# A change to a kernel

A Trainium2 kernel in Tile. Each change is traced through the code before it is run; then its result is given, and at the end why.

## The inputs

From the reference program:

~~~python
kernel_name = 'mk_conv_seq_d2_conv_nchw64_00641c'
def setup_inputs(seed: int = 0):
    np.random.seed(seed)
    _w = jnp.asarray
    def _rec_inputs():
        import jax
        import jax.numpy as jnp
        _gk = jax.random.key(seed)
        x = -0.0005207 + 1.001 * jax.random.normal(jax.random.fold_in(_gk, 1), (8, 64, 64, 64), jnp.float32)
        return x
    x = _rec_inputs()
    def _L0_conv_setup():
        import jax, jax.numpy as jnp
        import numpy as np
        B, C, H, W = (8, 64, 64, 64)
        C8 = C // 8
        key = jax.random.key(seed)
        ks = jax.random.split(key, 4)
        x = jax.random.normal(ks[0], (B, C, H, W), dtype=jnp.float32)
        Wf = jax.random.normal(ks[1], (C8, C), dtype=jnp.float32) * (1.0 / np.sqrt(C))
        Wg = jax.random.normal(ks[2], (C8, C), dtype=jnp.float32) * (1.0 / np.sqrt(C))
        Wh = jax.random.normal(ks[3], (C, C), dtype=jnp.float32) * (1.0 / np.sqrt(C))
        bf = jnp.zeros((C8,), dtype=jnp.float32)
        bg = jnp.zeros((C8,), dtype=jnp.float32)
        bh = jnp.zeros((C,), dtype=jnp.float32)
        return {'x': x, 'Wf': Wf, 'bf': bf, 'Wg': Wg, 'bg': bg, 'Wh': Wh, 'bh': bh}
    _L0_conv_all = _L0_conv_setup()
    _L0_conv_in = {k: v for k, v in _L0_conv_all.items() if k in ('Wf', 'bf', 'Wg', 'bg', 'Wh', 'bh', )}
    del _L0_conv_all
    def _L1_conv_setup():
        import jax, jax.numpy as jnp
        import numpy as np
        GROUPS = 8
        EPS = 1e-05
        def group_norm(x, gamma, beta):
            b, c, h, w = x.shape
            xg = x.reshape(b, GROUPS, c // GROUPS, h, w)
            mu = jnp.mean(xg, axis=(2, 3, 4), keepdims=True)
            var = jnp.mean((xg - mu) ** 2, axis=(2, 3, 4), keepdims=True)
            xn = ((xg - mu) * jax.lax.rsqrt(var + EPS)).reshape(b, c, h, w)
            return xn * gamma[None, :, None, None] + beta[None, :, None, None]
        key = jax.random.key(seed)
        ks = jax.random.split(key, 4)
        b, c, h, w = (4, 64, 64, 64)
        x = jax.random.normal(ks[0], (b, c, h, w), dtype=jnp.float32)
        gamma = jnp.ones((c,), dtype=jnp.float32)
        beta = jnp.zeros((c,), dtype=jnp.float32)
        w_qkv = jax.random.normal(ks[1], (3 * c, c), dtype=jnp.float32) * (1.0 / np.sqrt(c))
        b_qkv = jnp.zeros((3 * c,), dtype=jnp.float32)
        w_proj = jax.random.normal(ks[2], (c, c), dtype=jnp.float32) * (1.0 / np.sqrt(c))
        b_proj = jnp.zeros((c,), dtype=jnp.float32)
        return {'x': x, 'gamma': gamma, 'beta': beta, 'w_qkv': w_qkv, 'b_qkv': b_qkv, 'w_proj': w_proj, 'b_proj': b_proj}
    _L1_conv_all = _L1_conv_setup()
    _L1_conv_in = {k: v for k, v in _L1_conv_all.items() if k in ('gamma', 'beta', 'w_qkv', 'b_qkv', 'w_proj', 'b_proj', )}
    del _L1_conv_all
    return {
        "x": x,
        "L0_conv_Wf": _L0_conv_in["Wf"],
        "L0_conv_bf": _L0_conv_in["bf"],
        "L0_conv_Wg": _L0_conv_in["Wg"],
        "L0_conv_bg": _L0_conv_in["bg"],
        "L0_conv_Wh": _L0_conv_in["Wh"],
        "L0_conv_bh": _L0_conv_in["bh"],
        "L1_conv_gamma": _L1_conv_in["gamma"],
        "L1_conv_beta": _L1_conv_in["beta"],
        "L1_conv_w_qkv": _L1_conv_in["w_qkv"],
        "L1_conv_b_qkv": _L1_conv_in["b_qkv"],
        "L1_conv_w_proj": _L1_conv_in["w_proj"],
        "L1_conv_b_proj": _L1_conv_in["b_proj"],
    }
~~~

## The kernel

This version passes the check below. Parts that the changes do not touch are left out, as marked.

~~~python
from contextlib import ExitStack
import concourse.bass as bass
import concourse.tile as tile
from concourse import mybir
from concourse.bass import ds, ts
from concourse.masks import make_identity
from concourse._compat import with_exitstack
F32 = mybir.dt.float32
F32R = mybir.dt.float32r
I32 = mybir.dt.int32
AF = mybir.ActivationFunctionType
ALU = mybir.AluOpType
AX = mybir.AxisListType
PSUM = bass.MemoryType.PSUM
GROUPS = 8
EPS = 1e-5
CW = 512
P = 128
SUM_MIN = 1e-10
SUM_MAX = 1e18
def column(src):
    return src.rearrange("(c o) -> c o", o=1)
# ... lines 23 to 40 left out
):
    nc = tc.nc
    args = (x, WfT, bf, WgT, bg, WhT, bh, gamma, beta, WqkvT, bqkv, WpT, bp, out)
    flag = ctx.enter_context(tc.tile_pool(name="flag", bufs=1))
    n_bad = flag.tile([1, 1], I32, name="n_bad")
    fast_path(tc, n_bad, *args)
    reg = nc.values_load(n_bad[0:1, 0:1], min_val=0, max_val=2 * P)
    with tc.If(reg > 0):
        general_path(tc, *args)
@with_exitstack
def fast_path(
    ctx, tc, n_bad, x, WfT, bf, WgT, bg, WhT, bh, gamma, beta, WqkvT, bqkv, WpT, bp, out
):
    nc = tc.nc
    B, C, N = x.shape
    C8 = WfT.shape[1]
    NH = N // 2
    NC = NH // CW
    NT = NH // P
    TPC = CW // P
    GS = C // GROUPS
    const = ctx.enter_context(tc.tile_pool(name="const", bufs=1))
    xpool = ctx.enter_context(tc.tile_pool(name="xpool", bufs=3))
    proj = ctx.enter_context(tc.tile_pool(name="proj", bufs=1))
    ppool = ctx.enter_context(tc.tile_pool(name="ppool", bufs=6))
    work = ctx.enter_context(tc.tile_pool(name="work", bufs=2))
    small = ctx.enter_context(tc.tile_pool(name="small", bufs=2))
    dram = ctx.enter_context(tc.tile_pool(name="dram", bufs=1, space=bass.MemoryType.DRAM))
    psum = ctx.enter_context(tc.tile_pool(name="psum", bufs=1, space=PSUM))
    banks = psum.tile([P, 8, CW], F32, name="banks")
    pairs = [banks[:, 2 * k + 1 : 2 * k + 3, :] for k in range(3)]
    outer = (0, 7)
    turn = 0
    lent = None
    def pair():
        nonlocal turn
        if lent is not None:
            return pairs[lent]
        turn += 1
        return pairs[turn % 3]
    made_last = {}
    def in_order(made, engine="tensor"):
        if engine in made_last:
            tc.add_manual_dep(
                made.ins,
                made_last[engine].name,
                mybir.DependencyInfo(mybir.DependencyClass.NoSync, mybir.DependencyReason.DATA),
                reason="order",
            )
        made_last[engine] = made.ins
    class InOrder:
        def __getattr__(self, name):
            def made(*args, **kwargs):
                in_order(getattr(nc.vector, name)(*args, **kwargs), "vector")
            return made
    vector = InOrder()
    def matmul(*args, **kwargs):
        in_order(nc.tensor.matmul(*args, **kwargs))
    x_tiles = {}
    def load_x(b, cuts=(0, 2, 4)):
        t = xpool.tile([P, NH], F32, tag="x", name=f"x_{b}")
        for i, j in zip(cuts, cuts[1:]):
            for h in range(2):
                nc.sync.dma_start(
                    t[ts(h, C), i * CW : j * CW], x[b, :, h * NH + i * CW : h * NH + j * CW]
                )
        x_tiles[b] = t
    def both(name, src):
        t = const.tile([P, 1], F32, name=name)
        for h in range(2):
            nc.gpsimd.dma_start(t[ts(h, C), :], column(src))
        return t
    def twice(name, src):
        t = const.tile([P, C], F32, name=name)
        for h in range(2):
            nc.gpsimd.dma_start(t[ts(h, C), :], src)
        return t
    w1 = const.tile([P, 2, C8], F32, name="w1")
    for i, (w, queue) in enumerate(((WfT, nc.scalar), (WgT, nc.sync))):
        for h in range(2):
            queue.dma_start(w1[ts(h, C), i, :], w)
    load_x(0, (0, 1, 2, 4))
    wh = const.tile([P, C], F32, name="wh")
    for h in range(2):
        nc.scalar.dma_start(wh[ts(h, C), :], WhT)
    bias2 = const.tile([P, 2], F32, name="bias2")
    for i, bias in enumerate((bf, bg)):
        nc.gpsimd.dma_start(
            bias2[:, i : i + 1], bias.unsqueeze(0).broadcast_to([P // C8, C8])
        )
    bits = const.tile([P, 3], I32, name="bits")
# ... lines 132 to 138 left out
    lowmask2 = const.tile([P, 2], F32, name="lowmask2")
    masked = nc.vector.tensor_scalar(lowmask2, low, -1.0 / C8, None, op0=ALU.mult).ins
    direct = const.tile([P, 2, P], F32, name="direct")
    with tc.issue_after(masked):
# ... lines 143 to 151 left out
        wfg = const.tile([P, 2, 4, C8], F32, name="wfg")
        nc.vector.tensor_copy(wfg, w1.unsqueeze(2).broadcast_to([P, 2, 4, C8]))
    wfg = wfg.rearrange("p i s c -> p (i s c)")
    fgb_low = const.tile([P, 2], F32, name="fgb_low")
# ... lines 156 to 162 left out
    ident = const.tile([P, P], F32, name="ident")
    make_identity(nc, ident)
    ones = const.tile([P, C], F32, name="ones")
    nc.vector.memset(ones, 1.0)
    gavg = const.tile([P, 2, GROUPS, GS], F32, name="gavg")
# ... lines 168 to 180 left out
    QP = 2 * CW // P
    stash = const.tile([P, (2 * B * NC - 1) * QP], F32, name="stash")
    recips = [dram.tile([P, QP], F32, name=f"recips_{i}") for i in range(2 * B * NC)]
    k1 = {}
    def layer1_constants():
        wqk = const.tile([P, 2, C], F32, name="wqk")
# ... lines 187 to 191 left out
        wv = const.tile([C, C], F32, name="wv")
        nc.gpsimd.dma_start(wv, WqkvT[:, 2 * C : 3 * C])
        qkb = const.tile([P, 2], F32, name="qkb")
# ... lines 195 to 203 left out
        wvt = const.tile([C, 2, C], F32, name="wvt")
        wvp = const.tile([P, C], F32, name="wvp")
        more = const.tile([P, 3], F32, name="more")
        k1.update(wqk=wqk, qkb=qkb, gam=gam, pb=pb, wvp=wvp)
        def transposed():
            t0 = pair()
            in_order(nc.tensor.transpose(t0[:C, 0, 0:C], wv, ident[0:C, 0:C]))
            for h in range(2):
                nc.scalar.copy(wvt[:, h, :], t0[:C, 0, 0:C])
        def product():
            t1 = pair()
            matmul(
                t1[:, 0, 0:C], wvt.rearrange("m h c -> m (h c)"), wp[0:C, :],
                start=True, stop=True,
            )
            nc.scalar.copy(wvp, t1[:, 0, 0:C])
        def biases():
            t2 = pair()
            for h in range(2):
                rows = ts(h, C)
                for i in range(2):
                    matmul(
                        t2[rows, h, i : i + 1], wqk[rows, i ^ h, :], bet[rows, :],
                        start=True, stop=True,
                    )
                matmul(t2[rows, h, 2:3], wvp[rows, :], bet[rows, :], start=True, stop=False)
                matmul(t2[rows, h, 2:3], wp[rows, :], vb[rows, :], start=False, stop=True)
            for h in range(2):
                nc.scalar.copy(more[ts(h, C), :], t2[ts(h, C), h, 0:3])
            nc.vector.tensor_add(qkb, more[:, 0:2], qkb)
            nc.vector.tensor_add(pb, more[:, 2:3], pb)
        return [transposed, product, biases]
    class Attention:
        def __init__(self, b):
            self.b, self.name = b, f"l{self.kind}_{b}"
        def own(self, dtype):
            self.vt = proj.tile([P, 2, NT, C], F32, tag="v1", bufs=2, name=f"v1_{self.name}")
            return proj.tile([P, 3, NH], dtype, tag="kq", bufs=2, name=f"kq_{self.name}")
        def values(self, src, w, c):
            ps = pair()
            for t in range(TPC):
                for m in range(2):
                    for h in range(2):
                        matmul(
                            ps[ts(m, C), h, ts(t, C)], src[ts(h, C), ds(t * P + m * C, C)],
                            w[ts(h, C), :], start=True, stop=True,
                        )
            first_ = self.kind == self.b == c == 0
            copy = vector.tensor_copy if lent is None or first_ else nc.scalar.copy
            copy(
                self.vt[:, :, ts(c, TPC), :],
                ps[:, :, 0 : TPC * C].rearrange("k p (t c) -> k p t c", c=C),
            )
        def finish(self, acc, esum, c, index):
            n = f"{self.name}_{c}"
            raw = work.tile([P, CW], F32, tag="raw", bufs=4, name=f"raw_{n}")
            self.total(raw, acc)
            zt = small.tile([P, QP], F32, tag="zt", bufs=4, name=f"zt_{n}")
            width = CW // 2
            vector.tensor_add(esum[:, 0], esum[:, 0], esum[:, 1])
            r = None
            def sums(spare):
                if spare is not None:
                    z = banks[:, spare, :]
                else:
                    z = pair()[:, 0, :]
                zs = work.tile([P, width], F32, tag="zs", name=f"zs_{n}")
                for h in range(2):
                    for i in range(2):
                        row = 32 * (2 * h + i)
                        matmul(
                            z[row : row + 32, 0:width], ones[:, 0:32], esum[:, 0, h, ts(i, width)],
                            start=True, stop=True, tile_position=(0, row),
                        )
                nc.scalar.copy(zs, z[:, 0:width])
                for h in range(2):
                    for i in range(2):
                        row = 32 * (2 * h + i)
                        nc.sync.dma_start(zt[row : row + 32, :], zs[row : row + 1, :])
            def broadcast():
                nonlocal r
                r = work.tile([P, CW], F32, tag="r", name=f"r_{n}")
            def reciprocals():
                rt = stash[:, ts(index, QP)]
                vector.reciprocal(rt, zt)
                broadcast()
                dealt = recips[index]
                nc.sync.dma_start(dealt, rt)
                for h in range(2):
                    row = dealt[ts(h, C), :].rearrange("p e -> (p e)")
                    nc.sync.dma_start(r[ts(h, C), :], row.partition_broadcast(C))
            def result():
                vector.tensor_mul(raw, raw, r)
                self.residual(raw, c)
            return sums, reciprocals, result
        def end(self, acc, esum, e, t):
            c = NC - 1
            total = esum[:, 0]
            for part in (esum[:, 1], e[:, 0], e[:, 1]):
                vector.tensor_add(total, total, part)
            z, laid = pair()[:, 0, 0:QP], pair()[:, 0, :]
            parts = [(h, k) for h in range(2) for k in range(TPC)]
            for p in range(2):
                self.weigh(acc, e[:, p], t, p, False, p == 1, slice(0, CW))
            for i, (h, k) in enumerate(parts):
                matmul(
                    z[:, i : i + 1], total[:, h, ts(k, P)], ones[:, 0:1], start=True, stop=True
                )
            raw = work.tile([P, CW], F32, tag="raw", bufs=4, name="raw_end")
            self.total(raw, acc)
            rt = small.tile([P, QP], F32, tag="zt", bufs=4, name="rt")
            vector.reciprocal(rt, z)
            diag = work.tile([P, QP, P], F32, tag="full", bufs=1, name="diag")
            for h in range(2):
                vector.tensor_mul(
                    diag[:, ts(h, TPC), :],
                    ident.unsqueeze(1).broadcast_to([P, TPC, P]),
                    rt[:, ts(h, TPC)].unsqueeze(2).broadcast_to([P, TPC, P]),
                )
                matmul(
                    laid[ts(h, C), :], ones, diag[:, ts(h, TPC), :].rearrange("q k n -> q (k n)"),
                    start=True, stop=True,
                )
            bounds(rt, 1)
            for i in range(2):
                matmul(bad_ps, bad[:, i : i + 1], ones[:, 0:1], start=i == 0, stop=i == 1)
            vector.tensor_copy(n_bad, bad_ps)
            vector.tensor_mul(raw, raw, laid)
            self.residual(raw, c)
    class Layer0(Attention):
        kind = 0
        scale = 1.0
        banks = 1
        def before(self):
            def begin():
                if self.b == 1:
                    fg = self.own(F32R)
                else:
                    fg = proj.tile([P, 2, NH], F32R, tag="fg", name=f"fg_{self.name}")
                    self.vt = proj.tile([P, 2, NT, C], F32, tag="vt", name=f"vt_{self.name}")
                self.f, self.g = fg[:, 0, :], fg[:, 1, :]
                self.st = small.tile(
                    [P, NC, nc.vector.BN_STATS_DIM], F32, tag="st", name=f"st_{self.name}"
                )
                if self.b > 0:
                    self.project(0)
                else:
                    self.project_direct()
                    self.project(0, (1,))
            def rest():
                self.project(1)
                with tc.issue_after(self.sent.ins):
                    for b in (1, 2):
                        load_x(b)
            if self.b == 0:
                return [(-1, begin, True), (0, rest, True)] + [
                    (
                        (-1, 1, 5, 8)[c],
                        lambda c=c: self.values(x_tiles[0][:, ts(c, CW)], wh, c),
                        True,
                    )
                    for c in range(NC)
                ]
            at = (12, 28) if self.b == 1 else (17, 26)
            return [(at[0], begin, True), (at[1], lambda: self.project(1), True)] + [
                (
                    (34, 36, 42, 44)[c],
                    lambda c=c: self.values(x_tiles[self.b][:, ts(c, CW)], wh, c),
                    True,
                )
                for c in range(NC)
            ]
        def project_direct(self):
            ps = pair()
            full = work.tile([P, 2, CW], F32, tag="full", bufs=1, name="full_direct")
            high = work.tile([P, 2, CW], F32R, tag="high", bufs=1, name="high_direct")
            for i, dst in enumerate((self.f, self.g)):
                matmul(
                    ps[:, i, :], direct[:, i, :], x_tiles[self.b][:, 0:CW], start=True, stop=True
# ... lines 383 to 391 left out
        def project(self, k, js=(0, 1)):
# ... lines 393 to 401 left out
            full = work.tile([P, 2, CW], F32, tag="full", bufs=1, name=f"full_{n}")
            rows = slice(js[0] * C, P)
            nc.scalar.activation(full[rows], ps[rows], AF.Identity, bias=fgb[rows, :])
            high = work.tile([P, 2, CW], F32R, tag="high", bufs=1, name=f"high_{n}")
# ... lines 406 to 421 left out
        def scores(self, ps, t, p, h, c):
            rows = ts(2 * h + p, 32)
            matmul(
                ps, self.g[rows, ts(t, P)], self.f[rows, ts(c, CW)], start=True, stop=True
            )
        def weigh(self, acc, e, t, p, start, stop, cols):
            for h in range(2):
                matmul(
                    acc[0][ts(h, C), cols], self.vt[:, p, t, :], e[:, h, cols],
                    start=start, stop=stop,
                )
        def total(self, raw, acc):
            nc.scalar.copy(raw, acc[0])
        def residual(self, o, c):
            xc = x_tiles[self.b][:, ts(c, CW)]
            vector.scalar_tensor_tensor(xc, o, hb, xc, op0=ALU.add, op1=ALU.add)
            vector.bn_stats(self.st[:, c, :], xc)
    class Layer1(Attention):
        kind = 1
        scale = C**-0.5
        banks = 2
        def __init__(self, b, st):
            super().__init__(b)
            self.st = st
        def before(self):
            n = self.name
            xns = {}
            mv = small.tile([P, nc.vector.BN_AGGR_DIM], F32, tag="mv", name=f"mv_{n}")
            mu = small.tile([P, 1], F32, tag="mu", name=f"mu_{n}")
            v = small.tile([P, 1], F32, tag="v", name=f"v_{n}")
            self.mu, self.a = mu, small.tile([P, 1], F32, tag="a", name=f"a_{n}")
            def channels():
                vector.bn_aggr(mv, self.st())
            def means():
                ps = pair()
                matmul(ps[:, 0, 0:1], gavg, mv[:, 0:1], start=True, stop=True)
                nc.scalar.copy(mu, ps[:, 0, 0:1])
                d = small.tile([P, 1], F32, tag="d", name=f"d_{n}")
                vector.tensor_sub(d, mv[:, 0:1], mu)
                vector.scalar_tensor_tensor(v, d, d, mv[:, 1:2], op0=ALU.mult, op1=ALU.add)
            def deviations():
                ps = pair()
                matmul(ps[:, 0, 0:1], gavg, v, start=True, stop=True)
                ve = small.tile([P, 1], F32, tag="ve", name=f"ve_{n}")
                nc.scalar.copy(ve, ps[:, 0, 0:1])
                vector.tensor_scalar_add(ve, ve, EPS)
                guess = small.tile([P, 1], I32, tag="guess", name=f"guess_{n}")
# ... lines 469 to 475 left out
                w = small.tile([P, 1], F32, tag="w", name=f"w_{n}")
# ... lines 477 to 481 left out
            def normal(c):
                xns[c] = work.tile([P, CW], F32, tag="xn", bufs=1, name=f"xn_{n}_{c}")
                vector.tensor_scalar(
                    xns[c], x_tiles[self.b][:, ts(c, CW)], mu, self.a,
                    op0=ALU.subtract, op1=ALU.mult,
                )
            def begin():
                self.parts = self.own(F32)
                self.project(0, xns[0])
            at = [18, 22, 26] if self.b == 0 else [16, 20, 24]
            units = [(at[0], channels, False), (at[1], means, True), (at[2], deviations, True)]
            for c in range(NC):
                s = 31 + 8 * c if self.b == 0 else 30 + 8 * c
                units += [
                    (s - 4, lambda c=c: normal(c), False),
                    (s, begin if c == 0 else lambda c=c: self.project(c, xns[c]), True),
                    (s + 2, lambda c=c: self.values(xns[c], k1["wvp"], c), True),
                ]
            return units
        def project(self, c, xn):
            ps = pair()
            for i in range(2):
                for h in range(2):
# ... lines 505 to 509 left out
            for h in range(2):
                nc.scalar.activation(
                    self.parts[:, h, cols], ps[:, h, :], AF.Identity,
                    bias=k1["qkb"][:, h : h + 1],
                )
                nc.sync.dma_start(
                    self.parts[ts(h, C), 2, cols], self.parts[ts(1 - h, C), h, cols]
                )
        def scores(self, ps, t, p, c):
            for m in range(2):
                for h in range(2):
                    matmul(
                        ps[ts(m, C), h, :],
                        self.parts[ts(h, C), 2 if p == h else 1 - h, ds(t * P + m * C, C)],
                        self.parts[ts(h, C), h, ts(c, CW)], start=True, stop=True,
                    )
        def weigh(self, acc, e, t, p, start, stop, cols):
            for m in range(2):
                for h in range(2):
                    matmul(
                        acc[m][ts(h, C), cols], self.vt[ts(m, C), p, t, :],
                        e[ts(m, C), h, cols], start=start, stop=stop,
                    )
        def total(self, raw, acc):
            vector.tensor_copy(raw, acc[0])
            vector.tensor_add(raw, acc[1], raw)
        def residual(self, o, c):
            vector.scalar_tensor_tensor(
                o, o, k1["pb"], x_tiles[self.b][:, ts(c, CW)], op0=ALU.add, op1=ALU.add
            )
            for h in range(2):
                nc.sync.dma_start(out[self.b, :, ds(h * NH + c * CW, CW)], o[ts(h, C), :])
            if c == NC - 1 and self.b + 3 < B:
                load_x(self.b + 3)
    layers0 = [Layer0(b) for b in range(B)]
    layers1 = [Layer1(b, lambda b=b: layers0[b].st) for b in range(B)]
    order = [layers0[0]]
    for b in range(1, B):
        order += [layers0[b], layers1[b - 1]]
    order.append(layers1[B - 1])
    seq = [(at, c) for at in order for c in range(NC)]
    later = []
    count = 0
    PAIR, BANK = 1, 2
    def at_step(s, work_, takes=PAIR):
        nonlocal count
        later.append((s, count, work_, takes))
        later.sort(key=lambda u: u[:2])
        count += 1
    def take(s):
        due, taken = [], 0
        for u in [u for u in later if u[0] <= s]:
            if not (u[3] and taken):
                due.append(u)
                later.remove(u)
                taken = taken or u[3]
        return due, taken
    makes = layer1_constants()
    for i, u in enumerate(makes):
        at_step(NT + 2 + 2 * i, u)
    for s, u, buffer in layers0[0].before():
        if s < 0:
            u()
        else:
            at_step(s, u, buffer)
    for i, at in enumerate(order):
        if i > 0:
            where = max(k for k in range(i) if order[k].kind == 1 or k == min(i, 2) - 1)
            for s, u, buffer in at.before():
                at_step(where * NC * NT + s, u, buffer)
    ready = []
    acc = esum = first = None
    def due_part(ready, room):
        now_, left = [], []
        for k, j, e, cols in ready:
            size = (cols.stop - cols.start) // (CW // 2)
            if seq[k][0].kind == 1 or room >= size:
                now_.append((k, j, e, cols))
                room -= size
            elif room == 1 and 0 < j < 2 * NT - 1:
                mid = (cols.start + cols.stop) // 2
                now_.append((k, j, e, slice(cols.start, mid)))
                left.append((k, j, e, slice(mid, cols.stop)))
                room = 0
            else:
                left.append((k, j, e, cols))
                room = 0
        return now_, left
    def weigh(i, j, e, cols, now):
        nonlocal acc, esum, first
        at, c = seq[i]
        t, p = divmod(j, 2)
        n = f"{at.name}_{c}"
        if j == 0 and cols.start == 0:
            acc = [banks[:, outer[(c + m) % 2 if at.kind == 0 else m], :] for m in range(at.banks)]
            esum = work.tile([P, 2, 2, CW], F32, tag="esum", name=f"esum_{n}")
        at.weigh(acc, e[:, p], t, p, j == 0, j == 2 * NT - 1, cols)
        if p == 0 or cols.stop < CW:
            return
        if t == 0:
            first = e
        else:
            vector.tensor_add(esum, first if t == 1 else esum, e)
        if t == NT - 1:
            finished(i, now)
    def finished(i, now):
        nonlocal closed
        at, c = seq[i]
        closed = max(closed, 1)
        next_kind = seq[i + 1][0].kind if i + 1 < len(seq) else 1
        works = at.finish(acc, esum, c, i)
        sums, reciprocals, result = works
        delay = 7 if at.kind == 0 else 5
        spare = None
        if next_kind == 0:
            spare = outer[c % 2 if at.kind == 0 else 1]
        if at.kind == 1 and c < NC - 1:
            spare = None
        at_step(now + delay, lambda: sums(spare), PAIR if spare is None else BANK)
        layer1 = (i // NC + 1) * NC * NT
        if at.kind == 0 and at.b > 0 and c < NC - 1:
            when = layer1 + 1 + 2 * c
            steps = (when, when + 3)
        else:
            wait = 4 if next_kind == 0 else 3
            steps = (now + delay + wait, now + delay + 2 * wait)
        at_step(steps[0], reciprocals, 0)
        at_step(steps[1], result, 0)
    closed = 1
    def ended():
        nonlocal ready, closed
        closed = max(closed - 1, 0)
        for u in due:
            u[2]()
            if u[3] == BANK:
                closed = 1
        for r in batch:
            weigh(*r, now)
        ready = left + new
    bad = const.tile([P, 2], F32, name="bad")
    bad_ps = banks[0:1, 0, 0:1]
    def bounds(recip, i):
        ok = work.tile(list(recip.shape), F32, tag="raw", bufs=4, name=f"ok_{i}")
        vector.tensor_scalar(ok, recip, 1.0 / SUM_MAX, None, op0=ALU.is_ge)
        vector.scalar_tensor_tensor(
            ok, recip, 1.0 / SUM_MIN, ok, op0=ALU.is_le, op1=ALU.mult
        )
        least = small.tile([P, 1], F32, tag="least", name=f"least_{i}")
        vector.tensor_reduce(least, ok, axis=AX.X, op=ALU.min)
        vector.tensor_scalar(bad[:, i : i + 1], least, -1.0, 1.0, op0=ALU.mult, op1=ALU.add)
    at_step(len(seq) * NT - 3, lambda: bounds(stash, 0), 0)
    i = 0
    while i < len(seq):
        at, c = seq[i]
        if at.kind == 1:
            for j in range(0, 2 * NT, 2):
                now = i * NT + j // 2
                due, taken = take(now)
                batch, left = ready, []
                t = j // 2
                new = []
                both_ps = [pair(), pair()]
                for p in range(2):
                    at.scores(both_ps[p], t, p, c)
                e = ppool.tile([P, 2, 2, CW], F32, tag="e", name=f"e_{at.name}_{c}_{t}")
                for p in range(2):
                    nc.scalar.activation(e[:, p], both_ps[p], AF.Exp, scale=at.scale)
                    new.append((i, j + p, e, slice(0, CW)))
                ended()
            i += 1
            continue
        last = next(k for k in range(i, len(seq) + 1) if k == len(seq) or seq[k][0].kind == 1)
        units = [
            (k, t, p, h)
            for k in range(i, last) for t in range(NT) for p in range(2) for h in range(2)
        ]
        u = 0
        while u < len(units):
            k, t = units[u][:2]
            now = k * NT + t
            due, taken = take(now + 1)
            wide = 7 if closed == 0 and taken != BANK else 6
            batch, left = due_part(ready, wide - (2 if taken == PAIR else 0))
            free = outer[1]
            if batch:
                free = outer[(batch[-1][0] + 1) % 2]
                if seq[batch[-1][0]][0].kind == 1 or any(b[1] == 0 for b in batch):
                    closed = max(closed, 1)
            room = list(range(1, 7))
            if closed == 0 and taken != BANK:
                room = sorted(room + [free])
            if taken == PAIR:
                lent = 0 if room[-1] == 7 else 2
                room = [r for r in room if r not in (2 * lent + 1, 2 * lent + 2)]
            group = list(zip(units[u : u + len(room)], room))
            u += len(group)
            for (k, t, p, h), bank in group:
                seq[k][0].scores(banks[:, bank, :], t, p, h, seq[k][1])
            new = []
            while group:
                (k, t, p, h), bank = group[0]
                first_ = 2 * p + h
                n_ = min(4 - first_, len(group))
                at, c = seq[k]
                if first_ == 0:
                    e = ppool.tile([P, 2, 2, CW], F32, tag="e", name=f"e_{at.name}_{c}_{t}")
# ... lines 716 to 719 left out
                new += [
                    (k, 2 * t + p, e, slice(0, CW)) for (k, t, p, h), _ in group[:n_] if h == 1
                ]
                group = group[n_:]
            ended()
            lent = None
        i = last
    now = len(seq) * NT
    assert not later
    seq[-1][0].end(acc, esum, ready[0][2], NT - 1)
@with_exitstack
def general_path(
    ctx, tc, x, WfT, bf, WgT, bg, WhT, bh, gamma, beta, WqkvT, bqkv, WpT, bp, out
):
    nc = tc.nc
    B, C, N = x.shape
    C8 = WfT.shape[1]
    NT = N // P
    NC = N // CW
    GS = C // GROUPS
    NR = 4
    NH = N // 2
    const = ctx.enter_context(tc.tile_pool(name="g_const", bufs=1))
    xpool = ctx.enter_context(tc.tile_pool(name="g_xpool", bufs=1))
    ppool = ctx.enter_context(tc.tile_pool(name="g_ppool", bufs=3))
    work = ctx.enter_context(tc.tile_pool(name="g_work", bufs=2))
    small = ctx.enter_context(tc.tile_pool(name="g_small", bufs=2))
    ps_s = ctx.enter_context(tc.tile_pool(name="g_ps_s", bufs=3, space=PSUM))
    ps_a = ctx.enter_context(tc.tile_pool(name="g_ps_a", bufs=2, space=PSUM))
    wf = const.tile([C, P], F32, name="wf")
    wg = const.tile([C, P], F32, name="wg")
    fb = const.tile([P, 1], F32, name="fb")
    gb = const.tile([P, 1], F32, name="gb")
# ... lines 753 to 764 left out
    wh = const.tile([C, C], F32, name="wh")
    nc.sync.dma_start(wh, WhT)
    wq = const.tile([C, P], F32, name="wq")
    wk = const.tile([C, P], F32, name="wk")
    wv = const.tile([C, C], F32, name="wv")
    wp = const.tile([C, C], F32, name="wp")
    qb = const.tile([P, 1], F32, name="qb")
    kb = const.tile([P, 1], F32, name="kb")
    vb = const.tile([C, 1], F32, name="vb")
    pb = const.tile([C, 1], F32, name="pb")
    hb = const.tile([C, 1], F32, name="hb")
    gam = const.tile([C, 1], F32, name="gam")
    bet = const.tile([C, 1], F32, name="bet")
# ... lines 778 to 789 left out
    ident = const.tile([P, P], F32, name="ident")
    make_identity(nc, ident)
    gavg = const.tile([C, GROUPS, GS], F32, name="gavg")
# ... lines 793 to 802 left out
    pbe = const.tile([C, 1], F32, name="pbe")
    t0 = ps_s.tile([P, 2, CW], F32, tag="s", name="pbe_ps")
    nc.tensor.matmul(t0[:C, 0, 0:1], wp, vb, start=True, stop=True)
    nc.vector.tensor_add(pbe, t0[:C, 0, 0:1], pb)
    f_sb = const.tile([P, N], F32, name="f_sb")
    g_sb = const.tile([P, N // NR], F32, name="g_sb")
    q_sb = const.tile([C + 1, N], F32, name="q_sb")
    k_sb = const.tile([C + 1, N], F32, name="k_sb")
    q_hi = const.tile([P, N], F32, name="q_hi")
    k_hi = const.tile([P, NH], F32, name="k_hi")
    nc.gpsimd.memset(k_sb[C : C + 1, :], 1.0)
    vts = []
    for i in range(2):
        t = const.tile([P, NT, P], F32, name=f"vt_{i}")
        nc.gpsimd.memset(t[:, :, C:P], 1.0)
        vts.append(t)
    def values_t(vt, src, w, c, name):
        ps = ps_s.tile([P, 2, CW], F32, tag="s", name=name)
        for t in range(CW // P):
            nc.tensor.matmul(ps[:, 0, ts(t, C)], src[:, ts(t, P)], w, start=True, stop=True)
        nc.vector.tensor_copy(
            vt[:, ds(c * (CW // P), CW // P), 0:C],
            ps[:, 0, 0 : (CW // P) * C].rearrange("p (t c) -> p t c", c=C),
        )
    def shift_rows(mx, rows, name):
        negm = small.tile([P, NT], F32, tag="negm", name=f"negm_{name}")
        nc.vector.tensor_reduce(negm, mx, axis=AX.X, op=ALU.max, negate=True)
        ps = ps_s.tile([P, 2, CW], F32, tag="s", name=f"negm_ps_{name}")
        nc.tensor.transpose(ps[:NT, 0, 0:P], negm, ident)
        row = small.tile([NT, P], F32, tag="negr", name=f"negr_{name}")
        nc.vector.tensor_copy(row, ps[:NT, 0, 0:P])
        for r in rows:
            nc.sync.dma_start(r.rearrange("o (t p) -> o t p", p=P), row)
    def normalised(acc, name):
        rden = work.tile([C, CW], F32, tag="rden", name=f"rden_{name}")
        nc.vector.reciprocal(rden, acc[C:P, :])
        o = work.tile([C, CW], F32, tag="o", name=f"o_{name}")
        nc.vector.tensor_mul(o, acc[0:C, :], rden)
        return o
    class Layer0:
        kind = 0
        scale = 1.0
        def __init__(self, xt, vt):
            self.x, self.vt, self.name = xt, vt, "g0"
            self.chunks = [0, 2, 4, 6, 1, 3, 5, 7]
            self.keys = [
                ((2 * h) * (NT // NR) + t, (2 * h + 1) * (NT // NR) + t)
                for t in range(NT // NR)
                for h in range(NR // 2)
            ]
        def before(self):
            self.mx = small.tile([P, NT, NC // 2], F32, tag="mx", name=f"mx_{self.name}")
            yield from (lambda c=c: self.project(c) for c in range(NC))
            yield from (
                lambda i=i, k=k: self.piece(i, k) for i in range(NT) for k in range(NC // 2)
            )
            rows = [f_sb[ds(32 * r + C8, 1), :] for r in range(NR)]
            yield lambda: shift_rows(self.mx, rows, self.name)
        def project(self, c):
            xc = self.x[:, ts(c, CW)]
            ps = ps_s.tile([P, 2, CW], F32, tag="s", name=f"fg_{self.name}_{c}")
            nc.tensor.matmul(ps[:, 0, :], wf, xc, start=True, stop=True)
            nc.tensor.matmul(ps[:, 1, :], wg, xc, start=True, stop=True)
            nc.scalar.activation(f_sb[:, ts(c, CW)], ps[:, 0, :], AF.Identity, bias=fb)
            r = c // 2
            nc.vector.tensor_scalar_add(
                g_sb[ts(r, 32), ts(c % 2, CW)], ps[ts(r, 32), 1, :], gb[ts(r, 32), :]
            )
            values_t(self.vt, xc, wh, c, f"h_{self.name}_{c}")
        def piece(self, i, k):
            ps = ps_s.tile([P, 2, CW], F32, tag="s", name=f"p1_{self.name}_{i}_{k}")
            for h in range(2):
                c = self.chunks[2 * k + h]
                rows = ds(32 * (c // 2), C8)
                nc.tensor.matmul(
                    ps[:, h, :], f_sb[rows, ts(i, P)], g_sb[rows, ts(c % 2, CW)],
                    start=True, stop=True,
                )
            nc.vector.tensor_reduce(self.mx[:, i, k : k + 1], ps, axis=AX.XY, op=ALU.max)
        def scores(self, ps_ap, j, ib):
            r, t = divmod(j, NT // NR)
            rows = ds(32 * r, C8 + 1)
            nc.tensor.matmul(
                ps_ap, g_sb[rows, ts(t, P)], f_sb[rows, ts(ib, CW)], start=True, stop=True
            )
        def finish(self, acc, ib):
            o = normalised(acc, f"{self.name}_{ib}")
            xc = self.x[:, ts(ib, CW)]
            nc.vector.scalar_tensor_tensor(xc, o, hb, xc, op0=ALU.add, op1=ALU.add)
            return None
    class Layer1:
        kind = 1
        scale = C**-0.5
        keys = [(2 * p, 2 * p + 1) for p in range(NT // 2)]
        def __init__(self, xt, vt, out):
            self.x, self.vt, self.out, self.name = xt, vt, out, "g1"
        def before(self):
            self.mx = small.tile([P, NT, NC // 2], F32, tag="mx", name=f"mx_{self.name}")
            yield self.statistics
            yield from (lambda c=c: self.project(c) for c in range(NC))
            yield from (
                lambda i=i, k=k: self.piece(i, k) for i in range(NT) for k in range(NC // 2)
            )
            yield lambda: shift_rows(self.mx, [q_sb[C : C + 1, :]], self.name)
        def statistics(self):
            n = self.name
            xt = self.x
            st = small.tile([C, NC, nc.vector.BN_STATS_DIM], F32, tag="st", name=f"st_{n}")
            for c in range(NC):
                nc.vector.bn_stats(st[:, c, :], xt[:, ts(c, CW)])
            mv = small.tile([C, nc.vector.BN_AGGR_DIM], F32, tag="mv", name=f"mv_{n}")
            nc.vector.bn_aggr(mv, st)
            ps = ps_s.tile([P, 2, CW], F32, tag="s", name=f"gn_{n}")
            nc.tensor.matmul(ps[:C, 0, 0:1], gavg, mv[:, 0:1], start=True, stop=True)
            self.mu = small.tile([C, 1], F32, tag="mu", name=f"mu_{n}")
            nc.vector.tensor_copy(self.mu, ps[:C, 0, 0:1])
            d = small.tile([C, 1], F32, tag="d", name=f"d_{n}")
            nc.vector.tensor_sub(d, mv[:, 0:1], self.mu)
            v = small.tile([C, 1], F32, tag="v", name=f"v_{n}")
            nc.vector.scalar_tensor_tensor(v, d, d, mv[:, 1:2], op0=ALU.mult, op1=ALU.add)
            nc.tensor.matmul(ps[:C, 1, 0:1], gavg, v, start=True, stop=True)
            sd = small.tile([C, 1], F32, tag="sd", name=f"sd_{n}")
            nc.vector.tensor_scalar_add(sd, ps[:C, 1, 0:1], EPS)
            nc.scalar.activation(sd, sd, AF.Sqrt)
            rs = small.tile([C, 1], F32, tag="rs", name=f"rs_{n}")
            nc.vector.reciprocal(rs, sd)
            self.a = small.tile([C, 1], F32, tag="a", name=f"a_{n}")
            nc.vector.tensor_mul(self.a, rs, gam)
        def project(self, c):
            n = f"{self.name}_{c}"
            xn = work.tile([C, CW], F32, tag="xn", name=f"xn_{n}")
# ... lines 934 to 938 left out
            ps = ps_s.tile([P, 2, CW], F32, tag="s", name=f"qk_{n}")
# ... lines 940 to 953 left out
        def piece(self, i, k):
            ps = ps_s.tile([P, 2, CW], F32, tag="s", name=f"p1_{self.name}_{i}_{k}")
            nc.tensor.matmul(
                ps[:, 0, :], q_sb[0:C, ts(i, P)], k_sb[0:C, ts(k, CW)], start=True, stop=True
            )
            nc.tensor.matmul(
                ps[:, 1, :], q_hi[C:P, ts(i, P)], k_hi[C:P, ts(k, CW)], start=True, stop=True
            )
            nc.vector.tensor_reduce(self.mx[:, i, k : k + 1], ps, axis=AX.XY, op=ALU.max)
        def scores(self, ps_ap, j, ib):
            nc.tensor.matmul(
                ps_ap, k_sb[:, ts(j, P)], q_sb[:, ts(ib, CW)], start=True, stop=True
            )
        def finish(self, acc, ib):
            o = normalised(acc, f"{self.name}_{ib}")
            def projection():
                n = f"{self.name}_{ib}"
                ps = ps_s.tile([P, 2, CW], F32, tag="s", name=f"pr_{n}")
                nc.tensor.matmul(ps[:C, 0, :], wp, o, start=True, stop=True)
                y = work.tile([C, CW], F32, tag="y", name=f"y_{n}")
                nc.vector.scalar_tensor_tensor(
                    y, ps[:C, 0, :], pbe, self.x[:, ts(ib, CW)],
                    op0=ALU.add, op1=ALU.add,
                )
                nc.sync.dma_start(self.out[:, ts(ib, CW)], y)
            return projection
    def pass_two(at):
        late = None
        ready = None
        acc = None
        def weigh(ib, p, e):
            nonlocal acc, late
            if p == 0:
                acc = ps_a.tile([P, CW], F32, tag="a", name=f"acc_{at.name}_{ib}")
            last = len(at.keys) - 1
            for h in range(2):
                nc.tensor.matmul(
                    acc, at.vt[:, at.keys[p][h], :], e[:, h, :],
                    start=(p == 0 and h == 0), stop=(p == last and h == 1),
                )
            if p == last:
                late = at.finish(acc, ib)
        for s in range(NC * len(at.keys)):
            ib, p = divmod(s, len(at.keys))
            ps = ps_s.tile([P, 2, CW], F32, tag="s", name=f"p2_{at.name}_{s}")
            for h in range(2):
                at.scores(ps[:, h, :], at.keys[p][h], ib)
            e = ppool.tile([P, 2, CW], F32, tag="e", name=f"e_{at.name}_{s}")
# ... lines 1002 to 1011 left out
    with tc.For_i(0, B) as b:
        xt = xpool.tile([C, N], F32, tag="x", name="g_x")
        nc.sync.dma_start(xt, x[ds(b, 1), :, :].rearrange("o c n -> (o c) n"))
        for at in (
            Layer0(xt, vts[0]),
            Layer1(xt, vts[1], out[ds(b, 1), :, :].rearrange("o c n -> (o c) n")),
        ):
# ... lines 1019 to 1021 left out
def kernel(**inputs):
# ... lines 1023 to 1029 left out
    laid = [
        ("x", a["x"].reshape(b, c, h * w)),
        ("WfT", a["L0_conv_Wf"].T),
        ("bf", a["L0_conv_bf"]),
        ("WgT", a["L0_conv_Wg"].T),
        ("bg", a["L0_conv_bg"]),
# ... lines 1036 to 1045 left out
    arrays, args = {}, []
    for name, v in laid:
        v = _np.ascontiguousarray(v)
        arrays[f"in_{name}_dram"] = v
        args.append(
            nc.dram_tensor(
# ... lines 1052 to 1054 left out
    args.append(
        nc.dram_tensor("out_0_dram", (b, c, h * w), F32, kind="ExternalOutput").ap()
# ... lines 1057 to 1062 left out
~~~

## The check

Each version is built for the chip and then run in the instruction-level simulator with its race detector on. The run must end, and the outputs must be finite and agree with the reference within bounds. A version can fail by a data race, a semaphore race, a deadlock, NaN or inf, wrong values, a read of memory that it has not written, or a refusal by the build. The simulator fills memory that was never written with NaN and refuses most reads of bytes that still belong to an earlier tile. Tile gives a tile its slot at its first write; tiles of one tag take their slots in the order in which the code first writes them, while other ready work may be reordered; a deadlock over slots is found when the kernel is built.

## Change 1, to the kernel above

~~~diff
--- before.py
+++ after.py
@@ -44,7 +44,7 @@
     flag = ctx.enter_context(tc.tile_pool(name="flag", bufs=1))
     n_bad = flag.tile([1, 1], I32, name="n_bad")
     fast_path(tc, n_bad, *args)
-    reg = nc.values_load(n_bad[0:1, 0:1], min_val=0, max_val=2 * P)
+    reg = nc.values_load(n_bad[0:1, 0:1], min_val=0, max_val=9 * P)
     with tc.If(reg > 0):
         general_path(tc, *args)
 @with_exitstack
@@ -70,7 +70,7 @@
     banks = psum.tile([P, 8, CW], F32, name="banks")
     pairs = [banks[:, 2 * k + 1 : 2 * k + 3, :] for k in range(3)]
     outer = (0, 7)
-    turn = 0
+    turn = 2
     lent = None
     def pair():
         nonlocal turn
@@ -79,6 +79,7 @@
         turn += 1
         return pairs[turn % 3]
     made_last = {}
+    tight = False
     def in_order(made, engine="tensor"):
         if engine in made_last:
             tc.add_manual_dep(
@@ -91,7 +92,10 @@
     class InOrder:
         def __getattr__(self, name):
             def made(*args, **kwargs):
-                in_order(getattr(nc.vector, name)(*args, **kwargs), "vector")
+                it = getattr(nc.vector, name)(*args, **kwargs)
+                if tight:
+                    in_order(it, "vector")
+                return it
             return made
     vector = InOrder()
     def matmul(*args, **kwargs):
@@ -257,10 +261,11 @@
         def finish(self, acc, esum, c, index):
             n = f"{self.name}_{c}"
             raw = work.tile([P, CW], F32, tag="raw", bufs=4, name=f"raw_{n}")
-            self.total(raw, acc)
+            copied = self.total(raw, acc)
             zt = small.tile([P, QP], F32, tag="zt", bufs=4, name=f"zt_{n}")
             width = CW // 2
-            vector.tensor_add(esum[:, 0], esum[:, 0], esum[:, 1])
+            with tc.issue_after(copied.ins if self.kind == 1 else added):
+                vector.tensor_add(esum[:, 0], esum[:, 0], esum[:, 1])
             r = None
             def sums(spare):
                 if spare is not None:
@@ -298,37 +303,50 @@
             return sums, reciprocals, result
         def end(self, acc, esum, e, t):
             c = NC - 1
-            total = esum[:, 0]
-            for part in (esum[:, 1], e[:, 0], e[:, 1]):
-                vector.tensor_add(total, total, part)
-            z, laid = pair()[:, 0, 0:QP], pair()[:, 0, :]
-            parts = [(h, k) for h in range(2) for k in range(TPC)]
+            width = CW // 2
+            parts = [(h, i) for h in range(2) for i in range(2)]
+            groups = [slice(32 * g, 32 * (g + 1)) for g in range(4)]
+            ps, laid = pair(), pair()[:, 0, :]
+            z, dealt = ps[:, 0, 0:width], ps[:, 1, 0:QP]
+            both_e = ppool.tile([P, 2, 2, CW], F32, tag="e", name="both_e")[:, 0]
+            for k, src in enumerate((esum[:, 0], esum[:, 1], both_e)):
+                if k == 2:
+                    vector.tensor_add(both_e, e[:, 0], e[:, 1])
+                for rows, (h, i) in zip(groups, parts):
+                    matmul(
+                        z[rows, :], ones[:, 0:32], src[:, h, ts(i, width)],
+                        start=k == 0, stop=k == 2, tile_position=(0, rows.start),
+                    )
             for p in range(2):
                 self.weigh(acc, e[:, p], t, p, False, p == 1, slice(0, CW))
-            for i, (h, k) in enumerate(parts):
+            rt = work.tile([P, width], F32, tag="zs", name="rt")
+            vector.reciprocal(rt, z)
+            zs = work.tile([P, width], F32, tag="zs", name="zs_end")
+            nc.scalar.copy(zs, z)
+            raw = work.tile([P, CW], F32, tag="raw", bufs=4, name="raw_end")
+            nc.scalar.copy(raw, acc[0])
+            vector.tensor_add(raw, acc[1], raw)
+            for rows, (h, i) in zip(groups, parts):
                 matmul(
-                    z[:, i : i + 1], total[:, h, ts(k, P)], ones[:, 0:1], start=True, stop=True
-                )
-            raw = work.tile([P, CW], F32, tag="raw", bufs=4, name="raw_end")
-            self.total(raw, acc)
-            rt = small.tile([P, QP], F32, tag="zt", bufs=4, name="rt")
-            vector.reciprocal(rt, z)
-            diag = work.tile([P, QP, P], F32, tag="full", bufs=1, name="diag")
-            for h in range(2):
-                vector.tensor_mul(
-                    diag[:, ts(h, TPC), :],
-                    ident.unsqueeze(1).broadcast_to([P, TPC, P]),
-                    rt[:, ts(h, TPC)].unsqueeze(2).broadcast_to([P, TPC, P]),
-                )
-                matmul(
-                    laid[ts(h, C), :], ones, diag[:, ts(h, TPC), :].rearrange("q k n -> q (k n)"),
-                    start=True, stop=True,
-                )
-            bounds(rt, 1)
-            for i in range(2):
-                matmul(bad_ps, bad[:, i : i + 1], ones[:, 0:1], start=i == 0, stop=i == 1)
-            vector.tensor_copy(n_bad, bad_ps)
+                    laid[ts(h, C), ts(i, width)],
+                    ident[rows, rows.start : rows.start + 1].broadcast_to([32, C]), rt[rows, :],
+                    start=True, stop=True, tile_position=(rows.start, h * C),
+                )
             vector.tensor_mul(raw, raw, laid)
+            for g, rows in enumerate(groups):
+                for k in range(2):
+                    n = 2 * g + k
+                    matmul(
+                        dealt[:, n : n + 1], zs[rows.start : rows.start + 1, ts(k, P)],
+                        ones[rows.start : rows.start + 1, 0:1],
+                        start=True, stop=True, tile_position=(rows.start, 0),
+                    )
+            clipped = small.tile([P, QP], F32, tag="zt", bufs=4, name="clipped")
+            vector.tensor_scalar(clipped, dealt, SUM_MIN, SUM_MAX, op0=ALU.max, op1=ALU.min)
+            vector.tensor_tensor(bad[:, 1:], clipped, dealt, op=ALU.not_equal)
+            for i in range(1 + QP):
+                matmul(bad_ps, bad[:, i : i + 1], ones[:, 0:1], start=i == 0, stop=i == QP)
+            nc.scalar.copy(n_bad, bad_ps)
             self.residual(raw, c)
     class Layer0(Attention):
         kind = 0
@@ -532,7 +550,7 @@
                     )
         def total(self, raw, acc):
             vector.tensor_copy(raw, acc[0])
-            vector.tensor_add(raw, acc[1], raw)
+            return vector.tensor_add(raw, acc[1], raw)
         def residual(self, o, c):
             vector.scalar_tensor_tensor(
                 o, o, k1["pb"], x_tiles[self.b][:, ts(c, CW)], op0=ALU.add, op1=ALU.add
@@ -579,6 +597,7 @@
                 at_step(where * NC * NT + s, u, buffer)
     ready = []
     acc = esum = first = None
+    added = None
     def due_part(ready, room):
         now_, left = [], []
         for k, j, e, cols in ready:
@@ -596,7 +615,7 @@
                 room = 0
         return now_, left
     def weigh(i, j, e, cols, now):
-        nonlocal acc, esum, first
+        nonlocal acc, esum, first, added
         at, c = seq[i]
         t, p = divmod(j, 2)
         n = f"{at.name}_{c}"
@@ -609,7 +628,7 @@
         if t == 0:
             first = e
         else:
-            vector.tensor_add(esum, first if t == 1 else esum, e)
+            added = vector.tensor_add(esum, first if t == 1 else esum, e).ins
         if t == NT - 1:
             finished(i, now)
     def finished(i, now):
@@ -633,8 +652,13 @@
         else:
             wait = 4 if next_kind == 0 else 3
             steps = (now + delay + wait, now + delay + 2 * wait)
-        at_step(steps[0], reciprocals, 0)
-        at_step(steps[1], result, 0)
+        def behind(work_):
+            def made():
+                with tc.issue_after(added):
+                    work_()
+            return made
+        at_step(steps[0], behind(reciprocals), 0)
+        at_step(steps[1], behind(result), 0)
     closed = 1
     def ended():
         nonlocal ready, closed
@@ -646,21 +670,22 @@
         for r in batch:
             weigh(*r, now)
         ready = left + new
-    bad = const.tile([P, 2], F32, name="bad")
+    bad = const.tile([P, 1 + QP], F32, name="bad")
     bad_ps = banks[0:1, 0, 0:1]
-    def bounds(recip, i):
-        ok = work.tile(list(recip.shape), F32, tag="raw", bufs=4, name=f"ok_{i}")
+    def bounds(recip):
+        ok = work.tile(list(recip.shape), F32, tag="raw", bufs=4, name="ok")
         vector.tensor_scalar(ok, recip, 1.0 / SUM_MAX, None, op0=ALU.is_ge)
         vector.scalar_tensor_tensor(
             ok, recip, 1.0 / SUM_MIN, ok, op0=ALU.is_le, op1=ALU.mult
         )
-        least = small.tile([P, 1], F32, tag="least", name=f"least_{i}")
+        least = small.tile([P, 1], F32, tag="least", name="least")
         vector.tensor_reduce(least, ok, axis=AX.X, op=ALU.min)
-        vector.tensor_scalar(bad[:, i : i + 1], least, -1.0, 1.0, op0=ALU.mult, op1=ALU.add)
-    at_step(len(seq) * NT - 3, lambda: bounds(stash, 0), 0)
+        vector.tensor_scalar(bad[:, 0:1], least, -1.0, 1.0, op0=ALU.mult, op1=ALU.add)
+    at_step(len(seq) * NT - 3, lambda: bounds(stash), 0)
     i = 0
     while i < len(seq):
         at, c = seq[i]
+        tight = i < 2 * NC
         if at.kind == 1:
             for j in range(0, 2 * NT, 2):
                 now = i * NT + j // 2
@@ -726,6 +751,7 @@
         i = last
     now = len(seq) * NT
     assert not later
+    tight = True
     seq[-1][0].end(acc, esum, ready[0][2], NT - 1)
 @with_exitstack
 def general_path(
~~~

### Trace

1. Hunks in order.
- `max_val` goes from `2 * P` to `9 * P`: bound on `n_bad`.
- `turn` starts at 2: shifts the rotation over `pairs` (banks 1-2, 3-4, 5-6).
- `tight` flag: the vector NoSync chain applies only while it is set; `made` returns the instruction.
- `finish`: the `esum` fold is issued after `copied` or `added`.
- `end` rewritten: PSUM `z`, `dealt`, `laid`, `acc`, `bad_ps`; new tiles `both_e` (tag e), `rt` and `zs_end` (tag zs), `clipped` (tag zt); `diag` removed.
- `Layer1.total` returns its add; `added` records the latest `esum` add.
- `behind` wraps `reciprocals` and `result` in `issue_after(added)`.
- `bad` becomes `[P, 1 + QP]`; `bounds` writes column 0 only.
- `tight = i < 2 * NC` per trip, True before `end`.

2. Constants. N = 4096, NH = 2048, NC = 4, NT = 16, TPC = 4, QP = 8, width = 256, len(seq) = 64. `bad` has 9 columns of 0/1 over 128 partitions, so the sum is at most 9·128 = `9 * P`, which agrees with the bound.

3. Does `turn = 2` break the rotation? `pair()` increments first, so the first pair is `pairs[3 % 3]` = banks 1-2 instead of 3-4. Consecutive calls still give different pairs, `lent` overrides in the same way, and all accesses go through the tracked tile `banks`. `project_direct` is partly left out. Apart from `lent`, the printed lines name no fixed pair, so only timing moves.

4. Is `added` or `copied` ever None? `finished` is called from `weigh` at t = 15, straight after `added = vector.tensor_add(...).ins`. For kind 0 the conditional expression does not evaluate `copied.ins`; for kind 1 `total` returns what `made` returns. `behind` reads `added` when the work runs, always an earlier traced vector add. `tight` is read by closure from `fast_path`, where it is assigned. All edges point backwards in trace order.

5. Does the loosened vector order create a hazard? Data order on `esum`, `raw`, `stash`, `x_tiles` comes from Tile's read/write tracking, and the removed edges were NoSync. For slots, tiles of one tag keep their first-write order, and trace order is a valid schedule as before. `bn_stats` and `bn_aggr` communicate through the tile `st`. No cycle appears here.

6. New slots in `end`. Tag e has 6 slots; only the last `e` (t = 15) is still needed, since `esum` adds for t ≤ 14 are traced earlier, so `both_e` gets a slot. Only `both_e[:, 0]` is written, and only that is read. Tag zs has 2 slots: `rt` and `zs_end` are live together, and earlier `zs` tiles are released by DMAs traced earlier (`assert not later`). `clipped` takes a zt slot of 4. `raw_end` is unchanged in tag. Space does not grow except in `bad`.

7. Banks in `end`. `ps` = banks A, A+1; `z` in A columns 0:256, `dealt` in A+1 columns 0:8; `laid` is bank B, first of the next pair; `acc` is banks 0 and 7; `bad_ps` is bank 0.

8. The `z` accumulation. For k = 0, 1, 2 and group g, the output is partitions 32g..32g+31 with `tile_position=(0, rows.start)`, K = 128. Each group sits in its own quadrant; the Trainium skill, "PSUM — Partial Sum Buffer", states that a first matmul clears bits only for the quadrants it writes, so four open groups in one bank are independent. The sum is esum[0] + esum[1] + e[0] + e[1], matching the old total; `esum` holds t = 0..14. All are row tile 0, different column tiles, disjoint partitions, which is allowed.

9. Readers of `z`: `vector.reciprocal(rt, z)` and `nc.scalar.copy(zs, z)` both read bank A. Two engines on one bank of one tile are serialised by Tile. All 128 partitions × 256 columns were written in step 8.

10. The `laid` matmuls. Output `laid[ts(h, C), ts(i, width)]`, stationary `ident[rows, rows.start : rows.start + 1]` broadcast to [32, 64], `tile_position=(rows.start, h * C)`:
- g = 0: row tile 0, partitions 0-63, columns 0:256, bank B.
- g = 1: row tile 32, partitions 0-63, columns 256:512, bank B.
- g = 2: row tile 64, partitions 64-127, columns 0:256, bank B.
- g = 3: row tile 96, partitions 64-127, columns 256:512, bank B.
The values are right: each picks row `rows.start` of `rt`. But g = 0 and g = 1 are different row tiles writing the same bank and quadrants 0-1, back to back. What orders them? Only queue order: the edge of `in_order` is `DependencyClass.NoSync`. Their bytes are disjoint. The Trainium skill, "TensorE: Matmul & The Clock Gate", shows matmuls of different row groups starting about 4 ns apart and overlapping; in-order start and end does not prevent overlap. The same PSUM page as in step 8 says different row tiles may not access one bank at once, software must synchronise them, and that this raises the collision error at four or more columns. Here each writes 256 columns. Tile gives two TensorE instructions queue order only, and does not cover the row-tile case inside one PSUM tile; `banks` is one tile. Both wait on the same `rt`, so nothing falls between them.

11. How does the unchanged code treat row tiles? In `values`, rows `ts(h, C)` go to bank h; in `biases`, `t2[rows, h, ...]`; in `Layer1.scores`, `ps[ts(m, C), h, :]`; in `Layer1.weigh`, rows m go to `acc[m]`; `Layer0.scores` gives each unit its own bank. Each row tile has its own bank there. The removed `laid` matmuls used K = 128. The new loop is the first printed place that breaks that separation.

12. The `dealt` matmuls. n = 2g + k, K = 1, `tile_position=(rows.start, 0)`, output all 128 partitions, column n of bank A+1. n = 0, 1 use row tile 0; n = 2, 3 row tile 32; n = 6, 7 row tile 96. Between n = 1 and n = 2 the row tile changes on the same bank and all four quadrants, again with only the NoSync edge. A second conflict of the same kind. The operands `zs` and `ones` start at the matching partitions and are written. Tensor order puts these after the `laid` group.

13. The tail. `clipped` and `bad[:, 1:]` each take one PSUM input, `dealt`. `bad[:, 0:1]` is written by `bounds(stash)` at step 1021. The nine `bad_ps` matmuls form one group in bank 0, after `nc.scalar.copy(raw, acc[0])` has read it, ordered by tracking. `nc.scalar.copy(n_bad, bad_ps)` reads PSUM and writes int32 in SBUF; the Trainium skill does not say whether that conversion or the zero-step stationary operand is refused.

14. Weighing. Steps 2-9 and 13 close, apart from an unknown chance of refusal for the broadcast operand or the int32 copy. The unsynchronised row-tile writes into bank B (step 10) are present on every schedule, and those into bank A+1 (step 12) follow. The forecast is a PSUM bank conflict in `end`, first at the g = 0 / g = 1 `laid` matmuls.

Verdict before the run: it fails with a data race (chance of passing: 20 in 100).

### Result

The version failed with a data race.

~~~text
PsumBankConflict: PSUM bank conflict (core 0): PE WRITE(banks_82) and the earlier PE WRITE(banks_82) both use PSUM bank 5, partitions 0-31, and nothing orders them: the earlier instruction is PE instruction #14067 and engine PE is only synchronized with PE instructions through #14058. PSUM collision: two Tensor Engine matmuls from different row tiles (stationary operands at SBUF partitions 0 and 32, tiling mode 32x64) write the same PSUM bank quadrant (partitions 0-63 and 0-63) without ordering. The PE array runs different row tiles of one tiling mode concurrently; on trn2 this is NRT error 1004 (PSUM_COLLISION) at 4 or more fp32 columns per matmul and silently wrong sums at 1-2 columns.
Prior Instruction I-20262 :  PE Matmult wait:S[DVE_49]>=1599 out=[dt.float32@banks_82_set+2560:[[4096, 64], [1, 256]]] in=[dt.float32@rt_20255_set:[[256, 32], [1, 256]], dt.float32@ident_130_set:[[128, 32], [0, 64]]] start_tensor_calc=True stop_tensor_calc=True tile_size=(32, 64) tile_position=(0, 0) 
Current Instruction I-20263 :  PE Matmult out=[dt.float32@banks_82_set+2816:[[4096, 64], [1, 256]]] in=[dt.float32@rt_20255_set+8192:[[256, 32], [1, 256]], dt.float32@ident_130_set+4128:[[128, 32], [0, 64]]] start_tensor_calc=True stop_tensor_calc=True tile_size=(32, 64) tile_position=(32, 0) 
~~~

## Trying a fix

Step 10 found this: I-20262 and I-20263 are the g = 0 and g = 1 `laid` matmuls, at offsets 2560 and 2816 of bank 5. Step 12 names the same slip in `dealt`. A repair must remove the differing row tiles; contracting over all 128 partitions needs no extra bank.

~~~diff
--- before.py
+++ after.py
@@ -330,6 +330,6 @@
                 matmul(
                     laid[ts(h, C), ts(i, width)],
-                    ident[rows, rows.start : rows.start + 1].broadcast_to([32, C]), rt[rows, :],
-                    start=True, stop=True, tile_position=(rows.start, h * C),
+                    ident[:, rows.start : rows.start + 1].broadcast_to([P, C]), rt,
+                    start=True, stop=True,
                 )
             vector.tensor_mul(raw, raw, laid)
@@ -338,7 +338,7 @@
                     n = 2 * g + k
                     matmul(
-                        dealt[:, n : n + 1], zs[rows.start : rows.start + 1, ts(k, P)],
-                        ones[rows.start : rows.start + 1, 0:1],
-                        start=True, stop=True, tile_position=(rows.start, 0),
+                        dealt[:, n : n + 1], zs[:, ts(k, P)],
+                        ident[:, rows.start : rows.start + 1],
+                        start=True, stop=True,
                     )
             clipped = small.tile([P, QP], F32, tag="zt", bufs=4, name="clipped")
~~~

Both loops then contract over 128 partitions, so no two of their matmuls use different row tiles. The identity column still selects row `rows.start`, and `rt` and `zs` are written in full. Zero times an infinity would give NaN, but only for sums that `bad` flags anyway. No tile or bank is added. What remains is the untested tail: the `not_equal` test and the int32 copy into `n_bad`. A pass is likely. Chance of passing: 87 in 100.

The patched version passed the check.

The run confirms that both row-tile conflicts are gone and that the tail builds and passes on these inputs; it was not run on a chip. The patch cures the fault and gives up the overlap of the four row tiles. "A repair must remove the differing row tiles" is too strong: one bank per row tile would also do. "`bad` flags anyway" is unproven: an infinite sum fills 32 rows of `zs`, so `dealt` gets NaN, which no run tested.

## Why change 1 failed

The deciding rule is in the message and in the Trainium skill, "PSUM — Partial Sum Buffer": matmuls of different row tiles of one tiling mode run concurrently and may not write one bank × quadrant unsynchronised. Queue order is all that Tile gives two TensorE instructions inside one tile. Before the change, the `laid` and `z` matmuls in `end` contracted over all 128 rows, a single row tile.

A chip would be harmed: at 256 columns per matmul the page gives error 1004. The `dealt` loop wrote one column per matmul, where the page gives silently wrong sums; the check stopped before it.

The trace in hindsight. Step 10 decided it and holds; its bank B is bank 5. Step 12's second conflict was not reached in the failing run, and the patched version does not contain it. The doubts of steps 13 and 14 are settled for the check: the broadcast operand was built in the failing version, and `nc.scalar.copy(n_bad, bad_ps)` stands in the patched version, which passed. Step 3 ("only timing moves") and step 11 covered printed lines only; `project` and `project_direct` are partly left out.

To carry over. When a change adds matmuls of different row tiles, list bank and output quadrants for each: two row tiles of one tiling mode writing one bank × quadrant with nothing but queue order between them can collide, even on disjoint columns.
